# A change to a kernel

A Trainium2 kernel in Tile for eight cores. Each change is traced through the code before it is run; then its result is given, and at the end why.

## The inputs

From the reference program:

~~~python
kernel_name = 'mk_adaln_d2_jaxref_r8_9ef1ff'
~~~

The reference program's inputs, by name, type and shape, before any split over the cores:

~~~text
L0_attn_x: bfloat16 [2, 1024, 128]
L0_attn_Wq: bfloat16 [128, 128]
L0_attn_bq: bfloat16 [128]
L0_attn_Wl: bfloat16 [128, 32]
L0_attn_bl: bfloat16 [32]
L0_attn_Wk: bfloat16 [32, 128]
L0_attn_bk: bfloat16 [128]
L0_attn_Wv: bfloat16 [32, 128]
L0_attn_bv: bfloat16 [128]
L0_attn_Wo: bfloat16 [128, 128]
L0_attn_bo: bfloat16 [128]
L0_ffn_router_w: bfloat16 [8, 128]
L0_ffn_w1_w: bfloat16 [8, 512, 128]
L0_ffn_w1_b: bfloat16 [8, 512]
L0_ffn_w2_w: bfloat16 [8, 128, 512]
L0_ffn_w2_b: bfloat16 [8, 128]
L0_ffn_wg_w: bfloat16 [8, 512, 128]
L0_ffn_wg_b: bfloat16 [8, 512]
L0_c: bfloat16 [2, 128]
L0_wmod: bfloat16 [128, 768]
L1_attn_Wq: bfloat16 [128, 128]
L1_attn_bq: bfloat16 [128]
L1_attn_Wk: bfloat16 [128, 128]
L1_attn_bk: bfloat16 [128]
L1_attn_Wv: bfloat16 [128, 128]
L1_attn_bv: bfloat16 [128]
L1_attn_Wo: bfloat16 [128, 128]
L1_attn_bo: bfloat16 [128]
L1_ffn_shared_w1: bfloat16 [512, 128]
L1_ffn_shared_w2: bfloat16 [128, 512]
L1_ffn_experts_w1: bfloat16 [8, 512, 128]
L1_ffn_experts_w2: bfloat16 [8, 128, 512]
L1_ffn_gate_w: bfloat16 [8, 128]
L1_c: bfloat16 [2, 128]
L1_wmod: bfloat16 [128, 768]
~~~

## The kernel

This version passes the check below.

~~~python
from concourse import mybir
import concourse.bass as bass
from concourse.kernels.custom_comms.mesh import tile_mesh_allgather_device
F32 = mybir.dt.float32
BF = mybir.dt.bfloat16
ACT = mybir.ActivationFunctionType
ALU = mybir.AluOpType
AX = mybir.AxisListType
GROUPS = [list(range(8))]
H = 16
SCALE = 8 ** -0.5
LIMIT = 60.0
NA = 4
I32 = mybir.dt.int32
def input_shard_spec():
    return {
        "L0_attn_x": ("core_a", None, None),
        "L0_c": ("core_a", None),
        "L1_c": ("core_a", None),
    }
def kernel(tc, ins, outs):
    nc = tc.nc
    V, S, P, T = nc.vector, nc.scalar, nc.gpsimd, nc.tensor
    out = outs[0]
    with tc.sbuf_pool(name="sb", bufs=1) as sb, \
            tc.sbuf_pool(name="wk", bufs=2) as wk, \
            tc.psum_pool(name="psc", bufs=2) as psc, \
            tc.psum_pool(name="psb", bufs=2) as psb, \
            tc.psum_pool(name="psm", bufs=2) as psm:
        EN = mybir.EngineType
        zz = sb.tile([128, 512], BF, name="zz")
        idb = sb.tile([128, 128], BF, name="idb")
        idf = sb.tile([128, 128], F32, name="idf")
        hm = sb.tile([128, H], F32, name="hm")
        hmb16 = sb.tile([128, H], BF, name="hmb16")
        ones = sb.tile([1, 512], BF, name="ones")
        epst = sb.tile([128, 1], F32, name="epst")
        vx = sb.tile([128, 8, H, 9], BF, name="vx")
        P.memset(epst[:], 1e-5)
        mh = sb.tile([128, 1], F32, name="mh")
        P.memset(mh[:], -0.5)
        P.memset(idb[:], 0.0)
        P.affine_select(out=idb[:], in_=idb[:], pattern=[[-1, 128]], compare_op=ALU.not_equal,
                        fill=1.0, base=0, channel_multiplier=1)
        P.memset(hm[:], 1.0)
        P.affine_select(out=hm[:], in_=hm[:], pattern=[[-8, H]], compare_op=ALU.is_ge,
                        fill=0.0, base=0, channel_multiplier=1)
        P.affine_select(out=hm[:], in_=hm[:], pattern=[[8, H]], compare_op=ALU.is_ge,
                        fill=0.0, base=7, channel_multiplier=-1)
        hms = sb.tile([128, H], F32, name="hms")
        P.tensor_scalar(hms[:], hm[:], SCALE, None, ALU.mult)
        def load(name, shape, eng, view=None, dst=None):
            t = dst
            if t is None:
                t = sb.tile(shape, BF, name="w_" + name)
                t = t[:]
            src = ins[name]
            if view == "col":
                src = src[:].unsqueeze(1)
            elif view == "cT":
                src = src[0:1, :].rearrange("o d -> d o")
            elif len(src.shape) == 1:
                src = src[:].unsqueeze(0)
            else:
                src = src[:, :]
            eng.dma_start(out=t, in_=src)
            return t
        SQ, AQ, PQ = nc.sync, nc.scalar, nc.gpsimd
        xk = sb.tile([128, 8, 128], BF, name="xk")
        xsrc = ins["L0_attn_x"][0].rearrange("(p t) d -> p t d", p=128)
        SQ.dma_start(out=xk[:], in_=xsrc)
        cT = [load("L0_c", [128, 1], AQ, "cT"), None]
        wmod = [load("L0_wmod", [128, 768], AQ), None]
        tc.keep_in_program_order(S.preload_act_table_set("natural_log_exp_and_others"))
        Wl0 = load("L0_attn_Wl", [128, 32], SQ)
        Wkv0 = sb.tile([32, 2, 128], BF, name="Wkv0")
        load("L0_attn_Wk", None, SQ, dst=Wkv0[:, 0, :])
        load("L0_attn_Wv", None, SQ, dst=Wkv0[:, 1, :])
        Wq0 = load("L0_attn_Wq", [128, 128], SQ)
        bq0 = load("L0_attn_bq", [128, 1], SQ, "col")
        bl0 = load("L0_attn_bl", [32, 1], SQ, "col")
        bv0 = load("L0_attn_bv", [128, 1], SQ, "col")
        Wo0 = load("L0_attn_Wo", [128, 128], SQ)
        bo0 = load("L0_attn_bo", [1, 128], SQ)
        rw0 = load("L0_ffn_router_w", [8, 128], SQ)
        cT[1] = load("L1_c", [128, 1], SQ, "cT")
        wmod[1] = load("L1_wmod", [128, 768], SQ)
        P.memset(vx[:, :, :, 8:9], 1.0)
        P.memset(idf[:], 0.0)
        P.affine_select(out=idf[:], in_=idf[:], pattern=[[-1, 128]], compare_op=ALU.not_equal,
                        fill=1.0, base=0, channel_multiplier=1)
        wgT = sb.tile([128, 1, 4096], BF, name="wgT")
        w1T = sb.tile([128, 1, 4096], BF, name="w1T")
        w2T = sb.tile([128, 4, 1024], BF, name="w2T")
        v1T = sb.tile([128, 1, 4608], BF, name="v1T")
        v2T = sb.tile([128, 4, 1152], BF, name="v2T")
        tr = SQ.dma_start_transpose
        tr(out=wgT[:], in_=ins["L0_ffn_wg_w"][:, :, :].rearrange("e f d -> (e f) d"))
        tr(out=w1T[:], in_=ins["L0_ffn_w1_w"][:, :, :].rearrange("e f d -> (e f) d"))
        tr(out=w2T[:], in_=ins["L0_ffn_w2_w"][:, :, :].rearrange("e d f -> (e d) f"))
        tr(out=v1T[:, :, 0:512], in_=ins["L1_ffn_shared_w1"][:, :])
        tr(out=v1T[:, :, 512:4608], in_=ins["L1_ffn_experts_w1"][:, :, :].rearrange("e f d -> (e f) d"))
        tr(out=v2T[:, :, 0:128], in_=ins["L1_ffn_shared_w2"][:, :])
        tr(out=v2T[:, :, 128:1152], in_=ins["L1_ffn_experts_w2"][:, :, :].rearrange("e d f -> (e d) f"))
        mods = [None, None]
        def modulation(l):
            e = sb.tile([128, 1], F32, name=f"ce{l}")
            S.activation(e[:], cT[l], ACT.Exp, scale=-1.0)
            yield
            V.tensor_scalar(e[:], e[:], 1.0, None, ALU.add)
            yield
            V.reciprocal(e[:], e[:])
            yield
            scf = sb.tile([128, 1], F32, name=f"scf{l}")
            V.tensor_tensor(scf[:], cT[l], e[:], ALU.mult)
            yield
            sc = sb.tile([128, 2], BF, name=f"sc{l}")
            V.tensor_copy(sc[:, 0:1], scf[:])
            yield
            V.tensor_tensor(sc[:, 1:2], scf[:], sc[:, 0:1], ALU.subtract)
            pm = psm.tile([128, 4, 2], F32, name="pm", tag="m")
            for i, ch in enumerate((0, 1, 3, 4)):
                T.matmul(pm[:, i, :], wmod[l][:, ch * 128:(ch + 1) * 128], sc[:], start=True, stop=True)
            yield
            mcol = sb.tile([128, 4], F32, name=f"mcol{l}")
            V.reduce_sum(mcol[:], pm[:], axis=AX.X)
            yield
            V.tensor_scalar(mcol[:].rearrange("p (a b) -> p a b", b=2)[:, :, 1], mcol[:].rearrange("p (a b) -> p a b", b=2)[:, :, 1],
                            1.0, None, ALU.add)
            mods[l] = (mcol, sc)
            yield
        def gates(l):
            mcol, sc = mods[l]
            scb = sb.tile([128, 2, 128], BF, name=f"scb{l}")
            V.tensor_copy(scb[:], sc[:].unsqueeze(2).to_broadcast([128, 2, 128]))
            pg = psm.tile([128, 2, 128], F32, name="pg", tag="m")
            for i, ch in enumerate((2, 5)):
                for j in range(2):
                    T.matmul(pg[:, i, :], scb[:, j, :], wmod[l][:, ch * 128:(ch + 1) * 128],
                             start=(j == 0), stop=(j == 1))
            gr = sb.tile([128, 2, 128], F32, name=f"gr{l}")
            V.tensor_copy(gr[:], pg[:])
            sg = sb.tile([128, 2, 128], F32, name=f"sg{l}")
            V.tensor_scalar(sg[:], gr[:], 0.0, 2.0, ALU.is_ge, ALU.mult)
            mg = sb.tile([128, 2, 128], F32, name=f"mg{l}")
            V.scalar_tensor_tensor(mg[:], gr[:], -1.0, gr[:], ALU.mult, ALU.max)
            V.tensor_scalar(mg[:], mg[:], 0.25, None, ALU.max)
            gab = sb.tile([128, 2, 128], F32, name=f"gab{l}")
            V.scalar_tensor_tensor(gab[:], sg[:], -1.0, mg[:], ALU.add, ALU.mult)
            mods[l] = (mcol, gab)
        st = sb.tile([128, 8, 6], F32, name="st0")
        mv = sb.tile([128, 8, 2], F32, name="mv0")
        r0 = sb.tile([128, 8], F32, name="r0")
        xnT = sb.tile([128, 8, 128], BF, name="xnT")
        kts = [sb.tile([128, 512], BF, name=f"kT{i}") for i in range(2)]
        xf = xnT[:].rearrange("p a b -> p (a b)")
        def warm(n):
            for _ in range(n):
                w = psc.tile([128, 512], F32, name="warm", tag="sc")
                T.matmul(w[:], zz[:, 0:128], zz[:], start=True, stop=True)
        nb = sb.tile([128, 8], F32, name="nb0")
        def stats(h):
            for i in range(h * 4, h * 4 + 4):
                V.bn_stats(st[:, i, :], xk[:, i, :])
                yield
            for i in range(h * 4, h * 4 + 4):
                V.bn_aggr(mv[:, i, :], st[:, i, :])
            sl = slice(h * 4, h * 4 + 4)
            S.activation(r0[:, sl], mv[:, sl, 1], ACT.Ln, bias=epst[:])
            S.activation(r0[:, sl], r0[:, sl], ACT.Exp, scale=-0.5)
            yield
        def normed(i, eng):
            xn = wk.tile([128, 128], BF, name="xn", bufs=8)
            if eng is S:
                S.activation(xn[:], xk[:, i, :], ACT.Identity, scale=r0[:, i:i + 1], bias=nb[:, i:i + 1])
            else:
                eng.tensor_scalar(xn[:], xk[:, i, :], mv[:, i, 0:1], r0[:, i:i + 1], ALU.subtract, ALU.mult)
            return xn
        region = tc.manual_schedule(engines={EN.PE, EN.DVE, EN.Activation})
        with region:
            V.memset(zz[:], 0.0)
            warm(6)
            pidp = nc.tensor.partition_id()
            own = nc.tensor.snap((pidp % 4) * 256)
            pidv = nc.vector.partition_id()
            V.memset(ones[:], 1.0)
            V.tensor_copy(hmb16[:], hm[:])
            warm(2)
            m0 = modulation(0)
            s0 = stats(0)
            for _ in range(5):
                next(m0)
                next(s0)
            next(m0)
            pwl = psm.tile([32, 128], BF, name="pwl", tag="m")
            T.transpose(pwl[:], Wl0, idb[:])
            warm(2)
            wlT = sb.tile([32, 128], BF, name="wlT")
            wkv = sb.tile([128, 2, 128], BF, name="wkv")
            wq = sb.tile([128, 128], BF, name="wq")
            s1 = stats(1)
            next(s1)
            next(s1)
            next(s1)
            V.scalar_tensor_tensor(nb[:, 0:4], mv[:, 0:4, 0], -1.0, r0[:, 0:4], ALU.mult, ALU.mult)
            xns = [normed(0, P), normed(1, V), normed(2, S), normed(3, S)]
            V.tensor_copy(wlT[:], pwl[:])
            next(s1)
            next(s1)
            next(m0)
            next(m0)
            pkv = psm.tile([128, 256], F32, name="pkvw", tag="m")
            T.matmul(pkv[:], wlT[:], Wkv0[:].rearrange("p a b -> p (a b)"), start=True, stop=True)
            px0 = psb.tile([128, 4, 128], BF, name="px", tag="ptx")
            for t in range(4):
                T.transpose(px0[:, t, :], xns[t][:], idb[:])
            mcol0 = mods[0][0]
            V.tensor_scalar(wkv[:].rearrange("p a b -> p (a b)"), pkv[:], mcol0[:, 1:2], None, ALU.mult)
            S.copy(xnT[:, 0:4, :], px0[:])
            V.scalar_tensor_tensor(nb[:, 4:8], mv[:, 4:8, 0], -1.0, r0[:, 4:8], ALU.mult, ALU.mult)
            xns = [normed(4, V), normed(5, V), normed(6, V), normed(7, S)]
            V.tensor_scalar(wq[:], Wq0, mcol0[:, 1:2], None, ALU.mult)
            sab = sb.tile([128, 1], BF, name="sab")
            V.tensor_copy(sab[:], mcol0[:, 0:1])
            warm(1)
            pk0 = psc.tile([128, 512], F32, name="pk", tag="sc")
            T.matmul(pk0[:], wkv[:, 0, :], xf[:, 0:512], start=True, stop=True)
            pvs = [psb.tile([128, 4, H, 8], F32, name="pvv", tag="ptx")]
            for i in range(4):
                T.matmul(pvs[0][:, i].rearrange("p h d -> p (h d)"), xnT[:, i, :], wkv[:, 1, :], start=True, stop=True)
            px1 = psb.tile([128, 4, 128], BF, name="px", tag="ptx")
            for t, xn in enumerate(xns):
                T.transpose(px1[:, t, :], xn[:], idb[:])
            V.tensor_copy(kts[0][:], pk0[:])
            S.copy(xnT[:, 4:8, :], px1[:])
            pcq = psm.tile([128, 1], F32, name="pcq", tag="m")
            T.matmul(pcq[:], Wq0, sab[:], start=True, stop=True)
            cq = sb.tile([128, 1], F32, name="cq")
            V.tensor_tensor(cq[:], pcq[:], bq0, ALU.add)
            pk1 = psc.tile([128, 512], F32, name="pk", tag="sc")
            T.matmul(pk1[:], wkv[:, 0, :], xf[:, 512:1024], start=True, stop=True)
            S.copy(kts[1][:], pk1[:])
            pq = psm.tile([128, 2, 128], F32, name="pq", tag="m")
            T.matmul(pq[:].rearrange("p a b -> p (a b)"), wq[:], xf[:, bass.ds(own, 256)], start=True, stop=True)
            qT = sb.tile([128, 2, 128], BF, name="qT")
            pvs.append(psb.tile([128, 4, H, 8], F32, name="pvv", tag="ptx"))
            for i in range(4):
                T.matmul(pvs[1][:, i].rearrange("p h d -> p (h d)"), xnT[:, 4 + i, :], wkv[:, 1, :], start=True, stop=True)
            qms = {}
            def mask_q(h):
                t = sb.tile([128, 2, 128], BF, name=f"qm{h}")
                V.tensor_scalar(t[:], qT[:], hm[:, h:h + 1], None, ALU.mult)
                qms[0, h], qms[1, h] = t[:, 0, :], t[:, 1, :]
            def scores(s, h):
                sc = psc.tile([128, 8, 128], F32, name="sc", tag="sc")
                for j in range(8):
                    T.matmul(sc[:, j, :], kts[j // 4][:, (j % 4) * 128:(j % 4) * 128 + 128], qms[s, h],
                             start=True, stop=True)
                return sc
            for h in range(2):
                t = sb.tile([128, 128], BF, name=f"qa{h}")
                V.tensor_scalar(t[:], pq[:, 0, :], cq[:], hms[:, h:h + 1], ALU.add, ALU.mult)
                qms[0, h] = t[:]
            scs = [scores(0, 0), scores(0, 1)]
            S.copy(vx[:, 0:4, :, 0:8], pvs[0][:])
            V.tensor_scalar(qT[:], pq[:], cq[:], SCALE, ALU.add, ALU.mult)
            mask_q(2)
            V.tensor_copy(vx[:, 4:8, :, 0:8], pvs[1][:])
            for h in range(3, 5):
                mask_q(h)
            def masks():
                for h in range(5, H):
                    mask_q(h)
                    if h > 5 or h % 2:
                        yield
                for h in range(2):
                    t = sb.tile([128, 128], BF, name=f"qb{h}")
                    V.tensor_scalar(t[:], qT[:, 1, :], hm[:, h:h + 1], None, ALU.mult)
                    qms[1, h] = t[:]
                yield
            w2b = load("L0_ffn_w2_b", [8, 128], PQ)
            Wq1 = load("L1_attn_Wq", [128, 128], PQ)
            Wk1 = load("L1_attn_Wk", [128, 128], PQ)
            Wv1 = load("L1_attn_Wv", [128, 128], PQ)
            Wo1 = load("L1_attn_Wo", [128, 128], PQ)
            bq1 = load("L1_attn_bq", [1, 128], PQ)
            bk1 = load("L1_attn_bk", [1, 128], PQ)
            bv1 = load("L1_attn_bv", [1, 128], PQ)
            bo1 = load("L1_attn_bo", [1, 128], PQ)
            rw1 = load("L1_ffn_gate_w", [8, 128], PQ)
            bgr = sb.tile([128, 128], BF, name="bgr")
            P.memset(bgr[:], 0.0)
            PQ.dma_start(out=bgr[0:32, :], in_=ins["L0_ffn_wg_b"][:, :].rearrange("e (c f) -> (e c) f", f=128))
            b1r = sb.tile([128, 128], BF, name="b1r")
            P.memset(b1r[:], 0.0)
            PQ.dma_start(out=b1r[0:32, :], in_=ins["L0_ffn_w1_b"][:, :].rearrange("e (c f) -> (e c) f", f=128))
            x1 = [sb.tile([128, 128], F32, name=f"x1{i}") for i in range(2)]
            h2f = [sb.tile([128, 128], F32, name=f"h2f{i}") for i in range(2)]
            h2a = sb.tile([128, 128], BF, name="h2a")
            h2b = sb.tile([128, 2, 128], BF, name="h2b")
            gate0 = [sb.tile([128, 8], F32, name=f"gate0{i}") for i in range(2)]
            oTs = [sb.tile([128, 128], BF, name=f"oT{i}") for i in range(2)]
            on = sb.tile([128, 2, H, 8], BF, name="on")
            flag = sb.tile([1, 1], I32, name="flag")
            late = {}
            def mod_T(x, mcol, ca, hf, s, early=False):
                st = wk.tile([128, 6], F32, name="mst")
                mv = wk.tile([128, 2], F32, name="mmv")
                V.bn_stats(st[:], x)
                V.bn_aggr(mv[:], st[:])
                r = wk.tile([128, 1], F32, name="mr")
                V.tensor_scalar(r[:], mv[:, 1:2], 1e-5, None, ALU.add)
                P.tensor_tensor(r[:], r[:], mh[:], ALU.pow)
                yield
                xn = wk.tile([128, 128], F32, name="mxn")
                V.tensor_scalar(xn[:], x, mv[:, 0:1], r[:], ALU.subtract, ALU.mult)
                yield
                p = psm.tile([128, 128], F32, name="pmt", tag="m")
                T.transpose(p[:], xn[:], idf[:])
                if not early:
                    S.activation(h2b[:, s, :], p[:], ACT.Identity, scale=mcol[:, ca + 1:ca + 2], bias=mcol[:, ca:ca + 1])
                V.tensor_scalar(hf, p[:], mcol[:, ca + 1:ca + 2], mcol[:, ca:ca + 1], ALU.mult, ALU.add)
                if early:
                    P.tensor_copy(h2a[:], hf)
                    P.tensor_copy(h2b[:, s, :], hf)
                yield
            def route(hf, rTt, gate, renorm, early=False):
                p = psm.tile([128, 8], F32, name="pr", tag="m")
                T.matmul(p[:], hf, rTt[:], start=True, stop=True)
                lg = wk.tile([128, 8], F32, name="lg")
                V.tensor_copy(lg[:], p[:])
                m8 = wk.tile([128, 8], F32, name="m8")
                V.max(m8[:], lg[:])
                ex = wk.tile([128, 8], F32, name="ex")
                sm = wk.tile([128, 1], F32, name="sm")
                V.tensor_scalar(ex[:], lg[:], m8[:, 0:1], None, ALU.subtract)
                yield
                if early:
                    S.activation(ex[:], ex[:], ACT.Exp)
                    yield
                else:
                    th = wk.tile([128, 8], F32, name="th")
                    S.activation(th[:], ex[:], ACT.Tanh, scale=0.5)
                    yield
                    V.tensor_scalar(ex[:], th[:], -1.0, 1.0, ALU.mult, ALU.add)
                    V.reciprocal(ex[:], ex[:])
                    V.scalar_tensor_tensor(ex[:], th[:], 1.0, ex[:], ALU.add, ALU.mult)
                mk = wk.tile([128, 8], F32, name="mk")
                V.scalar_tensor_tensor(mk[:], lg[:], m8[:, 1:2], ex[:], ALU.is_ge, ALU.mult)
                V.reduce_sum(sm[:], (mk if renorm else ex)[:], axis=AX.X)
                V.reciprocal(sm[:], sm[:])
                V.tensor_scalar(gate, mk[:], sm[:], None, ALU.mult)
            def normalise(po, s):
                rl = wk.tile([128, H], F32, name="rl")
                V.reciprocal(rl[:], po[:, :, 8])
                V.tensor_tensor(on[:, s], po[:, :, 0:8], rl[:].unsqueeze(2).to_broadcast([128, H, 8]), ALU.mult)
            def attn_out(s, early=False):
                pt2 = psm.tile([128, 128], BF, name="pot", tag="m")
                T.transpose(pt2[:], on[:, s].rearrange("p h d -> p (h d)"), idb[:])
                oT = oTs[s]
                V.tensor_copy(oT[:], pt2[:])
                yield
                pw = psm.tile([128, 128], F32, name="pw", tag="m")
                T.matmul(pw[:], oT[:], late["Wog0"][:], start=True, stop=False)
                T.matmul(pw[:], ones[:, 0:128], late["bog0"][:], start=False, stop=True)
                V.tensor_tensor(x1[s][:], pw[:], xk[:, bass.ds((pidv % 4) * 2 + s, 1), :].rearrange("p o d -> p (o d)"), ALU.add)
                yield from mod_T(x1[s][:], mcol0, 2, h2f[s][:], s, early)
                yield from route(h2f[s][:], late["rT0"], gate0[s][:], False, early)
            def rT(rw, nm):
                p = psm.tile([128, 8], BF, name="prt", tag="m")
                T.transpose(p[:], rw, idb[0:8, 0:8])
                t = sb.tile([128, 8], F32, name=nm)
                V.tensor_copy(t[:], p[:])
                return t
            def scale_w2():
                gb = sb.tile([128, 128], BF, name="gb16")
                V.tensor_copy(gb[:], mods[0][1][:, 1, :])
                for c in range(4):
                    for a in range(0, 1024, 512):
                        w = w2T[:, c, a:a + 512].rearrange("p (e d) -> p e d", d=128)
                        V.tensor_tensor(w, w, gb[:].unsqueeze(1).to_broadcast([128, 4, 128]), ALU.mult)
                        yield
            def side():
                yield
                gates(0)
                gab = mods[0][1]
                late["Wog0"] = wg = sb.tile([128, 128], BF, name="wog0")
                V.tensor_tensor(wg[:], Wo0, gab[:, 0, :], ALU.mult)
                sq = sb.tile([128, 1280], BF, name="sq")
                P.tensor_tensor(sq[:, 0:256], qT[:].rearrange("p a b -> p (a b)"), qT[:].rearrange("p a b -> p (a b)"), ALU.mult)
                for i in range(2):
                    P.tensor_tensor(sq[:, 256 + i * 512:768 + i * 512], kts[i][:], kts[i][:], ALU.mult)
                yield
                p = psm.tile([32, 1], F32, name="plat", tag="m")
                T.matmul(p[:], Wl0, sab[:], start=True, stop=True)
                lat0 = sb.tile([32, 1], BF, name="lat0")
                V.tensor_tensor(lat0[:], p[:], bl0, ALU.add)
                yield
                yield
                p = psm.tile([128, 1], F32, name="pcv", tag="m")
                T.matmul(p[:], Wkv0[:, 1, :], lat0[:], start=True, stop=True)
                cv = sb.tile([128, 1], BF, name="cv")
                V.tensor_tensor(cv[:], p[:], bv0, ALU.add)
                yield
                p = psm.tile([1, 128], F32, name="pcb", tag="m")
                T.matmul(p[:], cv[:], Wo0, start=True, stop=True)
                br = sb.tile([1, 128], F32, name="br")
                V.tensor_tensor(br[:], p[:], bo0, ALU.add)
                late["bog0"] = bg = sb.tile([1, 128], BF, name="bog0")
                V.tensor_tensor(bg[:], br[:], gab[0:1, 0, :], ALU.mult)
                yield
                mx = sb.tile([H, 3], F32, name="mx")
                for i, (a, n) in enumerate(((0, 256), (256, 512), (768, 512))):
                    p = psm.tile([H, n], F32, name="pb", tag="m")
                    T.matmul(p[:], hmb16[:], sq[:, a:a + n], start=True, stop=True)
                    V.reduce_max(mx[:, i:i + 1], p[:], axis=AX.X)
                    yield
                V.tensor_tensor(mx[:, 1:2], mx[:, 1:2], mx[:, 2:3], ALU.max)
                V.tensor_tensor(mx[:, 0:1], mx[:, 0:1], mx[:, 1:2], ALU.mult)
                yield
                p = psm.tile([1, H], F32, name="pbt", tag="m")
                T.transpose(p[:], mx[:, 0:1], idf[0:H, 0:H])
                b1 = sb.tile([1, 1], F32, name="bnd")
                V.reduce_max(b1[:], p[:], axis=AX.X)
                V.tensor_scalar(flag[:], b1[:], LIMIT * LIMIT, None, ALU.is_lt)
                m1 = modulation(1)
                for _ in range(5):
                    next(m1)
                yield
                [*m1]
                yield
                gates(1)
                gab = mods[1][1]
                late["Wog1"] = wg = sb.tile([128, 128], BF, name="wog1")
                V.tensor_tensor(wg[:], Wo1, gab[:, 0, :], ALU.mult)
                late["bog1"] = bg = sb.tile([1, 128], BF, name="bog1")
                V.tensor_tensor(bg[:], bo1, gab[0:1, 0, :], ALU.mult)
                yield
                late["rT0"] = rT(rw0, "rT0")
                w2bg = sb.tile([8, 128], BF, name="w2bg")
                late["w2bg"] = w2bg
                V.tensor_tensor(w2bg[:], w2b, mods[0][1][0:8, 1, :], ALU.mult)
                yield
                late["rT1"] = rT(rw1, "rT1")
                yield
                late["bcol"] = bcol = sb.tile([128, 2, 32], F32, name="bcol")
                for i, t in enumerate((bgr, b1r)):
                    p = psm.tile([128, 32], BF, name="pbc", tag="m")
                    T.transpose(p[:], t[0:32, :], idb[0:32, 0:32])
                    V.tensor_copy(bcol[:, i, :], p[:])
                    yield
            def chain_a():
                yield
                yield
                for _ in attn_out(0, True):
                    yield
                    yield
            units = [(e, 0, 0) for e in range(NA)] + [(e, 1, 0) for e in range(NA)]
            units += [(e, 2, c) for e in range(NA, 8) for c in (0, 2)]
            gls, pls, hhs = {}, {}, {}
            def gl_bias(i):
                return units[i][1] < 2 or units[i][2] == 0
            def pl_bias(i):
                return i < NA
            def up(i, alloc=True):
                e, k, c = units[i]
                n = 256 if k == 2 else 128
                h2 = h2a[:] if k == 0 else h2b[:, 1, :] if k == 1 else h2b[:].rearrange("p a b -> p (a b)")
                m = 512 // n
                def mm(dst, w, b, c, m, bias):
                    if bias:
                        T.matmul(dst, b[:], idb[:, e * 4 + c:e * 4 + c + m].unsqueeze(2).to_broadcast([128, m, n]),
                                 start=True, stop=False)
                    for q in range(m):
                        f0 = e * 512 + (c + q) * 128
                        T.matmul(dst[:, q * n:q * n + n], w[:, 0, f0:f0 + 128], h2, start=not bias,
                                 stop=not bias or q == m - 1)
                if alloc:
                    gls[i] = psb.tile([128, 512], F32, name="pgl", tag="ptx")
                    pls[i] = pls[i - 1] if c else psc.tile([128, 1024], F32, name="pl", tag="sc")
                mm(gls[i][:], wgT, bgr, c, m, gl_bias(i))
                if c == 0:
                    mm(pls[i][:, 0:4 * n], w1T, b1r, 0, 4, pl_bias(i))
            groups = [(s, h) for s in range(2) for h in range(H)]
            pos = []
            extra = [masks(), side()]
            for g, (s, h) in enumerate(groups):
                if h == 0:
                    po = psb.tile([128, H, 9], F32, name="po", tag="ptx")
                    pos.append(po)
                pt = wk.tile([128, 8, 128], BF, name="pt", bufs=3)
                S.activation(pt[:], scs[g][:], ACT.Exp)
                if g + 2 < 32:
                    scs.append(scores(*groups[g + 2]))
                elif g == 30:
                    up(0)
                for j in range(8):
                    T.matmul(po[:, h, :], pt[:, j, :], vx[:, j, h, :], start=(j == 0), stop=(j == 7))
                if h == H - 1:
                    normalise(po, s)
                    if s == 0:
                        extra.append(chain_a())
                        extra.append(scale_w2())
                for x in list(extra):
                    next(x, None)
                if g == 22:
                    safe = nc.values_load(flag[0:1, 0:1], min_val=0, max_val=1)
        with tc.If(safe == 0):
            vxf = vx[:].rearrange("p j h d -> p j (h d)")
            onf = on[:].rearrange("p s h d -> p (s h d)")
            sc = pls[0]
            po = psm.tile([128, 9], F32, name="pof", tag="m")
            pp = psm.tile([128, 8, 128], BF, name="ppf", tag="m")
            for s in range(2):
                with tc.For_i(0, H) as h:
                    qh = wk.tile([128, 128], BF, name="qh")
                    V.tensor_scalar(qh[:], qT[:, s, :], hm[:, bass.ds(h, 1)], None, ALU.mult)
                    for j in range(2):
                        T.matmul(sc[:, j * 512:j * 512 + 512], qh[:], kts[j][:], start=True, stop=True)
                    m = wk.tile([128, 1], F32, name="fm_")
                    V.reduce_max(m[:], sc[:], axis=AX.X)
                    V.tensor_scalar(m[:], m[:], -1.0, None, ALU.mult)
                    pe = wk.tile([128, 8, 128], BF, name="pt", bufs=3)
                    S.activation(pe[:].rearrange("p a b -> p (a b)"), sc[:], ACT.Exp, bias=m[:])
                    for j in range(8):
                        T.transpose(pp[:, j, :], pe[:, j, :], idb[:])
                    pt = wk.tile([128, 8, 128], BF, name="pt", bufs=3)
                    V.tensor_copy(pt[:], pp[:])
                    for j in range(8):
                        T.matmul(po[:, 0:9], pt[:, j, :], vxf[:, j, bass.ds(h * 9, 9)], start=(j == 0), stop=(j == 7))
                    rf = wk.tile([128, 1], F32, name="rf")
                    V.reciprocal(rf[:], po[:, 8:9])
                    V.tensor_scalar(onf[:, bass.ds(h * 8 + s * 128, 8)], po[:, 0:8], rf[:], None, ALU.mult)
            for _ in attn_out(0, True):
                pass
            up(0, False)
        Wog1, bog1, rT1, bcol = late["Wog1"], late["bog1"], late["rT1"], late["bcol"]
        gT = [sb.tile([8, 128], BF, name=f"gT{i}") for i in range(2)]
        acc = [sb.tile([128, 128], F32, name=f"acc{i}") for i in range(2)]
        accp = [sb.tile([128, 128], F32, name=f"accp{i}") for i in range(2)]
        def bias2():
            for s in range(2):
                p = psm.tile([8, 128], F32, name="pgt", tag="m")
                T.transpose(p[:], gate0[s][:], idf[:])
                V.tensor_copy(gT[s][:], p[:])
                yield
            for s in range(2):
                p = psm.tile([128, 128], F32, name="pb2", tag="m")
                T.matmul(p[:], gT[s][:], late["w2bg"][:], start=True, stop=True)
                V.tensor_tensor(acc[s][:], p[:], x1[s][:], ALU.add)
                yield
        def down(i):
            e, k, c = units[i]
            if k == 2 and c == 0:
                return
            for s in (0, 1) if k == 2 else (k,):
                o = s * 128 if k == 2 else 0
                p = psm.tile([128, 128], F32, name="peo", tag="m")
                for q in range(4):
                    T.matmul(p[:], hhs[i][:, q, o:o + 128], w2T[:, q, e * 128:(e + 1) * 128],
                             start=(q == 0), stop=(q == 3))
                g = gate0[s][:, e:e + 1]
                if e >= 6:
                    V.scalar_tensor_tensor(acc[s][:], p[:], g, acc[s][:], ALU.mult, ALU.add)
                elif e == 0:
                    S.activation(accp[s][:], p[:], ACT.Copy, scale=g)
                else:
                    t = wk.tile([128, 128], F32, name="dn", bufs=4)
                    S.activation(t[:], p[:], ACT.Copy, scale=g)
                    P.tensor_tensor(accp[s][:], accp[s][:], t[:], ALU.add)
        mcol1, gab1 = mods[1]
        with tc.manual_schedule(engines={EN.PE, EN.DVE, EN.Activation, EN.Pool}):
            chain_b = attn_out(1)
            bias = bias2()
            next(chain_b)
            up(1)
            hooks = {(0, 0): chain_b, (0, 1): chain_b, (2, 0): chain_b, (3, 1): chain_b, (4, 1): chain_b, (5, 0): chain_b,
                     (6, 1): bias, (7, 1): bias, (8, 1): bias, (9, 1): bias}
            def hook(i, j):
                if (i, j) in hooks:
                    next(hooks[i, j], None)
            for i, (e, k, c) in enumerate(units):
                y = wk.tile([128, 512], BF, name="y", bufs=3)
                n = 256 if k == 2 else 128
                if gl_bias(i):
                    S.activation(y[:], gls[i][:], ACT.Gelu)
                else:
                    for q in range(2):
                        b = e * 4 + c + q
                        S.activation(y[:, q * n:q * n + n], gls[i][:, q * n:q * n + n], ACT.Gelu, bias=bcol[:, 0, b:b + 1])
                hook(i, 0)
                hhs[i] = hhs[i - 1] if c else wk.tile([128, 4, n], BF, name=f"hh{n}", bufs=4)
                if pl_bias(i):
                    V.tensor_tensor(hhs[i][:].rearrange("p a b -> p (a b)"), pls[i][:, 0:512], y[:], ALU.mult)
                else:
                    for q in range(512 // n):
                        b = e * 4 + c + q
                        V.scalar_tensor_tensor(hhs[i][:, c + q, :], pls[i][:, (c + q) * n:(c + q) * n + n],
                                               bcol[:, 1, b:b + 1], y[:, q * n:q * n + n], ALU.add, ALU.mult)
                hook(i, 1)
                if i > 1:
                    down(i - 2)
                if i + 2 < len(units):
                    up(i + 2)
            for i in (2, 1):
                down(len(units) - i)
        tc.keep_in_program_order(S.preload_act_table_set("natural_log_exp_and_others"))
        x2 = sb.tile([128, 2, 128], F32, name="x2")
        for s in range(2):
            V.tensor_tensor(x2[:, s, :], acc[s][:], accp[s][:], ALU.add)
        def norm2(x, nm):
            st = sb.tile([128, 2, 6], F32, name=nm + "st")
            mv = sb.tile([128, 2, 2], F32, name=nm + "mv")
            r = sb.tile([128, 2], F32, name=nm + "r")
            xn = sb.tile([128, 2, 128], F32, name=nm + "xn")
            for s in range(2):
                V.bn_stats(st[:, s, :], x[:, s, :])
            for s in range(2):
                V.bn_aggr(mv[:, s, :], st[:, s, :])
            V.tensor_scalar(r[:], mv[:, :, 1], 1e-5, None, ALU.add)
            P.tensor_tensor(r[:], r[:], mh[:].to_broadcast([128, 2]), ALU.pow)
            for s in range(2):
                V.tensor_scalar(xn[:, s, :], x[:, s, :], mv[:, s, 0:1], r[:, s:s + 1], ALU.subtract, ALU.mult)
            return xn
        with tc.manual_schedule(engines={EN.PE}):
            h3b = sb.tile([128, 2, 128], BF, name="h3b")
            xn = norm2(x2, "n3")
            p = psb.tile([128, 2, 128], F32, name="pt3", tag="ptx")
            warm(4)
            for s in range(2):
                T.transpose(p[:, s, :], xn[:, s, :], idf[:])
            S.activation(h3b[:, 0, :], p[:, 0, :], ACT.Identity, scale=mcol1[:, 1:2], bias=mcol1[:, 0:1])
            V.tensor_scalar(h3b[:, 1, :], p[:, 1, :], mcol1[:, 1:2], mcol1[:, 0:1], ALU.mult, ALU.add)
            warm(2)
            pk1 = psm.tile([128, 2, 128], F32, name="pk1", tag="m")
            pv1 = psm.tile([128, 2, 128], F32, name="pv1", tag="m")
            for s in range(2):
                T.matmul(pk1[:, s, :], ones[:, 0:128], bk1, start=True, stop=False)
                T.matmul(pk1[:, s, :], h3b[:, s, :], Wk1, start=False, stop=True)
            for s in range(2):
                T.matmul(pv1[:, s, :], ones[:, 0:128], bv1, start=True, stop=False)
                T.matmul(pv1[:, s, :], h3b[:, s, :], Wv1, start=False, stop=True)
            kf = sb.tile([128, 2, 128], BF, name="kf")
            v1 = sb.tile([128, 2, 129], BF, name="v1")
            P.memset(v1[:], 1.0)
            def feat(dst, p):
                t = wk.tile([128, 256], F32, name="fm")
                u = wk.tile([128, 256], F32, name="fu")
                S.activation(t[:], p, ACT.Exp)
                V.tensor_scalar(u[:], p, 0.0, None, ALU.max)
                V.scalar_tensor_tensor(dst, t[:], 1.0, u[:], ALU.min, ALU.add)
            def flat(t):
                return t[:].rearrange("p a b -> p (a b)")
            feat(flat(kf), flat(pk1))
            S.copy(v1[:, :, 0:128], pv1[:])
            pq1 = psb.tile([128, 256], F32, name="pq1", tag="ptx")
            T.matmul(pq1[:], bq1, ones[:, 0:256], start=True, stop=False)
            T.matmul(pq1[:], Wq1, flat(h3b), start=False, stop=True)
            warm(2)
            pkv = psm.tile([128, 129], F32, name="pkv", tag="m")
            for s in range(2):
                T.matmul(pkv[:], kf[:, s, :], v1[:, s, :], start=(s == 0), stop=(s == 1))
            bd = sb.tile([128, H, 8], F32, name="bd")
            hmb = hm[:].unsqueeze(2).to_broadcast([128, H, 8])
            V.tensor_tensor(bd[:], pkv[:, 0:128].rearrange("p (h m) -> p h m", h=H), hmb, ALU.mult)
            pay = sb.tile([128, 9], F32, name="pay")
            V.tensor_copy(pay[:, 8:9], pkv[:, 128:129])
            V.reduce_sum(pay[:, 0:8], bd[:].rearrange("p h m -> p m h"), axis=AX.X)
            qf = sb.tile([128, 256], BF, name="qf")
            feat(qf[:], pq1[:])
        evr = sb.tile([128, 8, 9], F32, name="evr")
        tile_mesh_allgather_device(tc, evr[:], pay[:], "R p f -> S p R f", replica_groups=GROUPS)
        tc.keep_in_program_order(S.preload_act_table_set("silu_and_others"))
        with tc.manual_schedule(engines={EN.PE}):
            kvs = sb.tile([128, 9], F32, name="kvs")
            V.reduce_sum(kvs[:], evr[:, bass.ds((pidv // 4) * 4, 4), :].rearrange("p r f -> p f r"), axis=AX.X)
            kvb = sb.tile([128, 144], BF, name="kvb")
            V.tensor_tensor(kvb[:, 0:128].rearrange("p (h m) -> p h m", h=H),
                            kvs[:, 0:8].unsqueeze(1).to_broadcast([128, H, 8]), hmb, ALU.mult)
            V.tensor_scalar(kvb[:, 128:144], hm[:], kvs[:, 8:9], None, ALU.mult)
            pnd = psb.tile([128, 2, 144], F32, name="pnd", tag="ptx")
            warm(6)
            for s in range(2):
                T.matmul(pnd[:, s, :], qf[:, s * 128:(s + 1) * 128], kvb[:], start=True, stop=True)
            rd = sb.tile([128, 2, H], F32, name="rd")
            V.tensor_scalar(rd[:], pnd[:, :, 128:144], 1e-6, None, ALU.max)
            V.reciprocal(rd[:], rd[:])
            on1 = sb.tile([128, 2, H, 8], BF, name="on1")
            oT1 = sb.tile([128, 2, 128], BF, name="oT1")
            for s in range(2):
                V.tensor_tensor(on1[:, s], pnd[:, s, 0:128].rearrange("p (h m) -> p h m", h=H),
                                rd[:, s].unsqueeze(2).to_broadcast([128, H, 8]), ALU.mult)
            p = psm.tile([128, 2, 128], BF, name="pot1", tag="m")
            warm(2)
            for s in range(2):
                T.transpose(p[:, s, :], on1[:, s].rearrange("p h d -> p (h d)"), idb[:])
            V.tensor_copy(oT1[:], p[:])
            x3 = sb.tile([128, 2, 128], F32, name="x3")
            h4f = sb.tile([128, 2, 128], F32, name="h4f")
            h4b = sb.tile([128, 2, 128], BF, name="h4b")
            gate1 = sb.tile([128, 2, 8], F32, name="gate1")
            p = psm.tile([128, 2, 128], F32, name="pw1", tag="m")
            for s in range(2):
                T.matmul(p[:, s, :], ones[:, 0:128], bog1[:], start=True, stop=False)
                T.matmul(p[:, s, :], oT1[:, s, :], Wog1[:], start=False, stop=True)
            V.tensor_tensor(x3[:], p[:], x2[:], ALU.add)
            xn = norm2(x3, "n4")
            p = psb.tile([128, 2, 128], F32, name="pt4", tag="ptx")
            warm(6)
            for s in range(2):
                T.transpose(p[:, s, :], xn[:, s, :], idf[:])
            S.activation(h4b[:, 0, :], p[:, 0, :], ACT.Identity, scale=mcol1[:, 3:4], bias=mcol1[:, 2:3])
            V.tensor_scalar(flat(h4f), flat(p), mcol1[:, 3:4], mcol1[:, 2:3], ALU.mult, ALU.add)
            S.activation(h4b[:, 1, :], p[:, 1, :], ACT.Identity, scale=mcol1[:, 3:4], bias=mcol1[:, 2:3])
            warm(1)
            pairs = [(0, 1), (2, 3), (4, 5), (6, 7), (8,)]
            work = [(s, pr) for s in range(2) for pr in pairs]
            acc1 = sb.tile([128, 2, 128], F32, name="acc1")
            yb = sb.tile([128, 2, 128], BF, name="yb")
            def up(s, pr):
                ph = psc.tile([128, len(pr), 4, 128], F32, name="ph", tag="sc")
                for i, e in enumerate(pr):
                    for c in range(4):
                        f0 = e * 512 + c * 128
                        T.matmul(ph[:, i, c, :], v1T[:, 0, f0:f0 + 128], h4b[:, s, :], start=True, stop=True)
                hs = wk.tile([128, len(pr), 4, 128], BF, name="hs", bufs=3)
                S.activation(hs[:], ph[:], ACT.Silu)
                return hs
            def down1(s, pr, hs):
                for i, e in enumerate(pr):
                    p = psm.tile([128, 128], F32, name="peo1", tag="m")
                    for c in range(4):
                        T.matmul(p[:], hs[:, i, c, :], v2T[:, c, e * 128:(e + 1) * 128],
                                 start=(c == 0), stop=(c == 3))
                    if e == 0:
                        V.tensor_copy(acc1[:, s, :], p[:])
                    else:
                        V.scalar_tensor_tensor(acc1[:, s, :], p[:], gate1[:, s, e - 1:e], acc1[:, s, :],
                                               ALU.mult, ALU.add)
                    if e == 8:
                        V.tensor_tensor(acc1[:, s, :], acc1[:, s, :], gab1[:, 1, :], ALU.mult)
                        V.tensor_tensor(yb[:, s, :], acc1[:, s, :], x3[:, s, :], ALU.add)
            hss = [up(*work[0])]
            for s in range(2):
                with tc.high_priority():
                    [*route(h4f[:, s, :], rT1, gate1[:, s, :], True)]
            for i, w in enumerate(work):
                if i + 1 < len(work):
                    hss.append(up(*work[i + 1]))
                down1(*w, hss[i])
        every = sb.tile([128, 2, 8, 128], BF, name="every")
        ov = out[:, :, :].rearrange("b (p q s) d -> p b q s d", q=4, p=128)
        for s in range(2):
            tile_mesh_allgather_device(tc, every[:, s], yb[:, s, :], "R p f -> S p R f", replica_groups=GROUPS)
        for s in range(2):
            for b in range(2):
                nc.sync.dma_start(out=ov[:, b, :, s, :], in_=every[:, s, b * 4:b * 4 + 4, :])
~~~

## The check

Each version is built for the chip and then run in the instruction-level simulator with its race detector on. The run must end, and the outputs must be finite and agree with the reference within bounds. A version can fail by a data race, a semaphore race, a deadlock, NaN or inf, wrong values, a read of memory that it has not written, or a refusal by the build. The simulator fills memory that was never written with NaN and refuses most reads of bytes that still belong to an earlier tile. Tile gives a tile its slot at its first write; tiles of one tag take their slots in the order in which the code first writes them, while other ready work may be reordered; a deadlock over slots is found when the kernel is built.

## Change 1, to the kernel above

~~~diff
--- before.py
+++ after.py
@@ -318,6 +318,7 @@
                 p = psm.tile([128, 128], F32, name="pmt", tag="m")
                 T.transpose(p[:], xn[:], idf[:])
                 if not early:
+                    yield
                     S.activation(h2b[:, s, :], p[:], ACT.Identity, scale=mcol[:, ca + 1:ca + 2], bias=mcol[:, ca:ca + 1])
                 V.tensor_scalar(hf, p[:], mcol[:, ca + 1:ca + 2], mcol[:, ca:ca + 1], ALU.mult, ALU.add)
                 if early:
@@ -343,12 +344,19 @@
                     S.activation(th[:], ex[:], ACT.Tanh, scale=0.5)
                     yield
                     V.tensor_scalar(ex[:], th[:], -1.0, 1.0, ALU.mult, ALU.add)
+                    yield
                     V.reciprocal(ex[:], ex[:])
+                    yield
                     V.scalar_tensor_tensor(ex[:], th[:], 1.0, ex[:], ALU.add, ALU.mult)
+                    yield
                 mk = wk.tile([128, 8], F32, name="mk")
                 V.scalar_tensor_tensor(mk[:], lg[:], m8[:, 1:2], ex[:], ALU.is_ge, ALU.mult)
                 V.reduce_sum(sm[:], (mk if renorm else ex)[:], axis=AX.X)
+                if not early:
+                    yield
                 V.reciprocal(sm[:], sm[:])
+                if not early:
+                    yield
                 V.tensor_scalar(gate, mk[:], sm[:], None, ALU.mult)
             def normalise(po, s):
                 rl = wk.tile([128, H], F32, name="rl")
@@ -574,8 +582,9 @@
             bias = bias2()
             next(chain_b)
             up(1)
-            hooks = {(0, 0): chain_b, (0, 1): chain_b, (2, 0): chain_b, (3, 1): chain_b, (4, 1): chain_b, (5, 0): chain_b,
-                     (6, 1): bias, (7, 1): bias, (8, 1): bias, (9, 1): bias}
+            hooks = {(0, 1): chain_b, (1, 1): chain_b, (2, 0): chain_b, (2, 1): chain_b, (3, 1): chain_b, (4, 0): chain_b,
+                     **{(5, 2 + q): chain_b for q in range(4)}, (6, 2): chain_b, (6, 3): chain_b,
+                     (7, 1): bias, (8, 2): bias, (9, 2): bias, (10, 2): bias}
             def hook(i, j):
                 if (i, j) in hooks:
                     next(hooks[i, j], None)
@@ -597,6 +606,7 @@
                         b = e * 4 + c + q
                         V.scalar_tensor_tensor(hhs[i][:, c + q, :], pls[i][:, (c + q) * n:(c + q) * n + n],
                                                bcol[:, 1, b:b + 1], y[:, q * n:q * n + n], ALU.add, ALU.mult)
+                        hook(i, 2 + q)
                 hook(i, 1)
                 if i > 1:
                     down(i - 2)
~~~

### Trace

1. The hunks in order.
- `mod_T`: one `yield` when `not early`, between `T.transpose(p[:], xn[:], idf[:])` and the two readers of `pmt` (psm, tag "m", bufs 2). It touches `h2b[:, s, :]` and `hf`.
- `route`: three `yield`s in the Tanh branch around the `ex` operations, and two under `if not early` around `V.reciprocal(sm[:], sm[:])`. It touches the wk tiles `th`, `ex`, `mk`, `sm` and the gate.
- `hooks`: chain_b is now advanced at (0,1), (1,1), (2,0), (2,1), (3,1), (4,0), (5,2..5), (6,2), (6,3), and bias at (7,1), (8,2), (9,2), (10,2).
- Unit loop: `hook(i, 2 + q)` is added inside the `else` loop of the `hhs` multiply.
No shape, operand or instruction changes; only trace order does.

2. Segments of `attn_out(1)`, where `early` is False:
- #1 transpose and `oT` copy.
- #2 `pw`, `x1[1]`, bn_stats, bn_aggr, `r`, pow.
- #3 `xn`.
- #4 transpose into `pmt`.
- #5 `h2b[:, 1, :]` and `h2f[1]`.
- #6 `pr` matmul, `lg`, `m8`, `ex` subtract.
- #7 Tanh.
- #8 `ex` tensor_scalar.
- #9 reciprocal.
- #10 `ex` scalar_tensor_tensor.
- #11 `mk` and the sum.
- #12 reciprocal of `sm`.
- #13 gate write.
Thirteen `next` calls are needed to reach the gate write. The old form had seven segments, matched by one `next(chain_b)` plus six hooks.

3. Are there thirteen calls now? One sits before the loop, six are listed singly, four are at (5, 2..5), and two are at (6,2) and (6,3): 1+6+4+2 = 13. The `**{...}` merge gives keys (5,2), (5,3), (5,4), (5,5), and none repeats another key.

4. Does each key fire? `hook(i, 2 + q)` runs only where `pl_bias(i)` is false, and `return i < NA` with NA = 4 makes that i >= 4. Units 0-3 are k=0, 4-7 are k=1, and 8-15 are k=2 with (e,c) = (4,0), (4,2), (5,0) and so on. For i = 5 and 6, n = 128, so `range(512 // n)` gives q = 0..3 and keys 2..5 fire. For i = 8, 9, 10, n = 256, so q = 0, 1 and key 2 fires. The keys (x,0) and (x,1) are called every trip. All 17 keys fire, so chain_b gets its 13 advances and bias its four.

5. Does `up(4)` read `h2b[:, 1, :]` before it is traced as written? `up(4)` is called at the end of trip i = 2 through `if i + 2 < len(units)`. By hand: #1 before the loop, #2 (0,1), #3 (1,1), #4 (2,0), #5 (2,1). Within trip 2 the order is Gelu, hook (2,0), the `hhs[2]` product, hook (2,1), `down(0)`, `up(4)`. The activation `S.activation(h2b[:, s, :], p[:], ...)` is therefore traced before the matmuls, and the dependency is recorded. `up(2)` and `up(3)` are k=0 and read `h2a`, written by chain_a or the fallback. `up(8)` onwards reads both halves of `h2b`; half 0 is the early path's copy. The margin at `up(4)` is only one call, but it is enough.

6. Is `gate0[1]` ready? Its first reader in `down` is unit 4 (e=0, k=1), called as `down(i - 2)` at i = 6. #13 is at (6,3), inside the q loop of trip 6, where q = 1; `hook(6,1)` and `down(4)` come afterwards. Advance by advance: (4,0) #7, (5,2) #8, (5,3) #9, (5,4) #10, (5,5) #11, (6,2) #12, (6,3) #13. The write `V.tensor_scalar(gate, mk[:], sm[:], ...)` precedes `S.activation(accp[s][:], p[:], ACT.Copy, scale=g)`. One hook fewer would have left it unwritten; here it is written.

7. bias2: (7,1) transposes `gate0[0]`, (8,2) `gate0[1]`, (9,2) writes `acc[0]`, and (10,2) writes `acc[1]`. The first reader of `acc` is `down` with e >= 6. Unit 12 has c = 0 and returns at once; unit 13 is reduced at i = 15. `x1[1]` comes from #2. The order holds. `accp[1]` is started by unit 4 (e == 0) before units 5, 6, 7 add to it, unchanged.

8. Can a suspended `pmt` block the psm slots? The tag has two. `pmt` is written at (2,0) and read at (2,1); only `V.tensor_tensor(hhs[i]...)` lies between, and it takes no psm tile. `down(0)` allocates `peo` after both readers. Every other psm tile of the chain (`pot`, `pw`, `pr`) and of bias2 is filled and read inside one segment. PE, DVE, Activation and Pool are all held to one trace order here, and each of these slot waits points at an earlier-traced reader, so no cycle forms.

9. psb and psc: `up(i+2)` takes the slot of `gls[i]`, whose Gelu is traced at the head of trip i. `pls[i+2]` follows the multiply of trip i, and the hooks inside that multiply touch neither pool. `pls[10]` at the end of i = 8 needs the tile two earlier, `pls[7]`, consumed in trip 7. The order is sound.

10. wk tiles now live across yields: `mr` and `mmv` (#2 to #3), `mxn` (#3 to #4), `ex`, `lg`, `m8` (#6 to #11), `th` (#7 to #10), `sm` and `mk` (#11 to #13). Could another user of those names take the slot? `route` and `mod_T` otherwise run in chain_a, which is either exhausted or last advanced before this region, and in the fallback before it; `route` alone runs again in layer 1 later. `down` uses `dn`, and the loop uses `y` and `hh128`/`hh256`. No collision arises. `hh128` keeps its four buffers with at most three in use.

11. Does the early chain change? With `early` True the new yields are all in the `else` branch or behind `if not early`, so chain_a keeps its count and `late["rT0"]` timing. The fallback `for _ in attn_out(0, True)` exhausts its generator. `[*route(h4f..., True)]` has the new yields but the list display drains it, so `gate1` is complete.

12. New neighbours on DVE: the `hhs` product now alternates with [128, 8] and [128, 1] operations, for instance `V.reciprocal(ex[:], ex[:])` after another write of `ex`. The Trainium skill (VectorE page) warns that the pipeline drain does not make a same-engine read after write safe; these operands are pool tiles, so the waits are generated from tracked accesses. All operands start at partition 0, so the two-quadrant hang condition is not met. Tanh falls between Gelus as before, at (4,0); only a table load could shift.

13. Weighing: no fault was found. The riskiest accesses are `scale=g` on `gate0[1]` in `down(4)`, closed by hook (6,3) as the thirteenth advance, and `h2b[:, 1, :]` in `up(4)`, closed by hook (2,1). Arithmetic is unchanged, so the forecast is that the version passes.

Verdict before the run: it passes the check (chance of passing: 95 in 100).

### Result

The version passed the check.

## Why change 1 passed

A near version read memory that it had not written, or went out of bounds:

~~~text
concourse.bass_interp.WorkerFailure: Worker process crashed during simulation: 1 (exit code 1), 2 (exit code 1), 3 (exit code 1), 4 (exit code 1), 5 (exit code 1), 6 (exit code 1), 7 (exit code 1), 8 (exit code 1)
Worker 1 raised RuntimeError: Attempt to read data for sbuf tensor h2b_378 (id: 82) accessed memory that's uninitialized
(The other workers' errors are in this exception's `raised`, and on stderr.)
~~~

From that version to this one:

~~~diff
--- before.py
+++ after.py
@@ -321,5 +321,4 @@
                     yield
                     S.activation(h2b[:, s, :], p[:], ACT.Identity, scale=mcol[:, ca + 1:ca + 2], bias=mcol[:, ca:ca + 1])
-                    yield
                 V.tensor_scalar(hf, p[:], mcol[:, ca + 1:ca + 2], mcol[:, ca:ca + 1], ALU.mult, ALU.add)
                 if early:
@@ -346,10 +345,17 @@
                     yield
                     V.tensor_scalar(ex[:], th[:], -1.0, 1.0, ALU.mult, ALU.add)
+                    yield
                     V.reciprocal(ex[:], ex[:])
+                    yield
                     V.scalar_tensor_tensor(ex[:], th[:], 1.0, ex[:], ALU.add, ALU.mult)
+                    yield
                 mk = wk.tile([128, 8], F32, name="mk")
                 V.scalar_tensor_tensor(mk[:], lg[:], m8[:, 1:2], ex[:], ALU.is_ge, ALU.mult)
                 V.reduce_sum(sm[:], (mk if renorm else ex)[:], axis=AX.X)
+                if not early:
+                    yield
                 V.reciprocal(sm[:], sm[:])
+                if not early:
+                    yield
                 V.tensor_scalar(gate, mk[:], sm[:], None, ALU.mult)
             def normalise(po, s):
@@ -577,7 +583,7 @@
             next(chain_b)
             up(1)
-            hooks = {(0, 1): chain_b, (1, 1): chain_b, (2, 0): chain_b, (3, 0): chain_b, (3, 1): chain_b, (4, 1): chain_b,
-                     (5, 0): chain_b, (5, 1): chain_b,
-                     (6, 1): bias, (7, 1): bias, (8, 1): bias, (9, 1): bias}
+            hooks = {(0, 1): chain_b, (1, 1): chain_b, (2, 0): chain_b, (2, 1): chain_b, (3, 1): chain_b, (4, 0): chain_b,
+                     **{(5, 2 + q): chain_b for q in range(4)}, (6, 2): chain_b, (6, 3): chain_b,
+                     (7, 1): bias, (8, 2): bias, (9, 2): bias, (10, 2): bias}
             def hook(i, j):
                 if (i, j) in hooks:
@@ -601,4 +607,5 @@
                         V.scalar_tensor_tensor(hhs[i][:, c + q, :], pls[i][:, (c + q) * n:(c + q) * n + n],
                                                bcol[:, 1, b:b + 1], y[:, q * n:q * n + n], ALU.add, ALU.mult)
+                        hook(i, 2 + q)
                 hook(i, 1)
                 if i > 1:
~~~

Each `yield` only moves the point where later instructions are traced, so every reader in the unit loop must be traced after its writer.

The tightest place is `h2b[:, 1, :]`. With the new `yield` after the `pmt` transpose, its `S.activation` is the fifth advance of chain_b. The advances are the bare `next(chain_b)`, then (0,1), (1,1), (2,0) and (2,1). `up(i + 2)` closes trip 2 with `up(4)`, the first unit with k = 1, whose matmuls read that half. The key `(2, 1): chain_b` puts the write ahead of it, with only `down(0)` between them.

The near version shows what the key prevents. It had the same `yield` before the activation, but its fifth advance was `(3, 0)`, in the trip after `up(4)`. Its run stopped on an uninitialized read of `h2b_378`. The message names the tensor but not the reader; by the printed code, the only reads of the second half traced before that advance are the matmuls of `up(4)`. The rule comes from the code and the message: a read traced before its write has no write to wait for.

The second risk is `gate0[1]`. It takes the thirteenth advance, (6,3), reached through `hook(i, 2 + q)`. `down(4)` reads the gate later in trip 6, after `hook(i, 1)`.

On a chip. No chip run of this version is shown, and a pass in the simulator leaves that open.

The trace in hindsight. Step 5 decided it by placing the fifth advance at (2,1), before `up(4)`; step 6 did the same for `gate0[1]`.

Step 4 is false in "All 17 keys fire": there are 12 chain_b keys and 4 bias keys, 16 in all. The thirteenth advance of chain_b is the bare `next(chain_b)` before the loop.

Step 12 can mislead in "as before, at (4,0)": only the place between Gelus is as before, since the earlier hooks reached Tanh at (4,1). Both places lie between the Gelus of units 4 and 5.

The pass confirms that no read preceded its write in the simulator's run, and that the `pmt` tile held across a yield caused no slot deadlock when the kernel was built. No step rested on left-out lines.

To carry over. When yields are added to a generator driven by a hook table, recount which advance now performs each write, and check that its key fires before the first traced reader, here `up(4)` for `h2b[:, 1, :]` and `down(4)` for `gate0[1]`.
